# A change to a kernel

A Trainium2 kernel in raw Bass. Each change is traced through the code before it is run; then its result is given, and at the end why.

## The inputs

From the reference program:

~~~python
kernel_name = 'mk_xattn_ffn_d4_seqx_r4_f92e62'
~~~

The reference program's inputs, by name, type and shape:

~~~text
x: float32 [4, 1024, 256]
ctx_1024: float32 [4, 77, 256]
mask_1x1xSxS2_ik0: int32 [1, 1, 1024, 77]
L0_xattn_Wq: float32 [256, 256]
L0_xattn_bq: float32 [256]
L0_xattn_Wk: float32 [256, 256]
L0_xattn_bk: float32 [256]
L0_xattn_Wv: float32 [256, 256]
L0_xattn_bv: float32 [256]
L0_xattn_Wo: float32 [256, 256]
L0_xattn_bo: float32 [256]
L0_ffn_signatures_raw: float32 [64, 256]
L0_ffn_knot_values: float32 [8]
L0_ffn_temperature: float32 [1]
L0_ffn_compress_w1: float32 [256, 64]
L0_ffn_compress_b1: float32 [64]
L0_ffn_compress_w2: float32 [64, 2]
L0_ffn_compress_b2: float32 [2]
L0_ffn_spline_w1: float32 [64, 2, 16]
L0_ffn_spline_b1: float32 [64, 16]
L0_ffn_spline_w2: float32 [64, 16, 1]
L0_ffn_spline_b2: float32 [64, 1]
L0_ffn_directions: float32 [64, 256]
L0_ffn_norm_gamma: float32 [256]
L0_ffn_norm_beta: float32 [256]
L0_ffn_output_scale: float32 [1]
L1_xattn_Wq: float32 [256, 256]
L1_xattn_bq: float32 [256]
L1_xattn_Wk: float32 [256, 16]
L1_xattn_bk: float32 [16]
L1_xattn_Wv: float32 [256, 16]
L1_xattn_bv: float32 [16]
L1_xattn_Wo: float32 [256, 256]
L1_xattn_bo: float32 [256]
L1_ffn_router: float32 [256, 8]
L1_ffn_experts_gate: float32 [8, 256, 128]
L1_ffn_experts_up: float32 [8, 256, 128]
L1_ffn_experts_down: float32 [8, 128, 256]
L1_ffn_shared_gate: float32 [256, 256]
L1_ffn_shared_up: float32 [256, 256]
L1_ffn_shared_down: float32 [256, 256]
L2_xattn_w1_w: float32 [256, 256]
L2_xattn_w1_b: float32 [256]
L2_xattn_w2_w: float32 [256, 512]
L2_xattn_w2_b: float32 [256]
L2_ffn_group_centroids: float32 [8, 256]
L2_ffn_expert_centroids: float32 [32, 256]
L2_ffn_bias: float32 [32]
L2_ffn_wg: float32 [32, 256, 512]
L2_ffn_wu: float32 [32, 256, 512]
L2_ffn_wd: float32 [32, 512, 256]
L2_ffn_sg: float32 [256, 512]
L2_ffn_su: float32 [256, 512]
L2_ffn_sd: float32 [512, 256]
L3_xattn_w_out: float32 [256, 256]
L3_xattn_b_out: float32 [256]
L3_ffn_w1: float32 [1024, 256]
L3_ffn_conv_w: float32 [1024, 1, 3]
L3_ffn_conv_b: float32 [1024]
L3_ffn_w2: float32 [256, 1024]
~~~

## The kernel

This version passes the check below. Parts that the changes do not touch are left out, as marked.

~~~python
import concourse.bass as bass
from concourse import mybir
from contextlib import ExitStack
import numpy as np
f32 = mybir.dt.float32
bf16 = mybir.dt.bfloat16
i32 = mybir.dt.int32
u32 = mybir.dt.uint32
f32r = mybir.dt.float32r
ALU = mybir.AluOpType
ACT = mybir.ActivationFunctionType
AX = mybir.AxisListType.X
P = 128
B, S, D = 4, 1024, 256
# ... lines 15 to 19 left out
G = 2
TT = 4
TOK = TT * P
GT = G * TT
NT, NCL, TPC = 64, 8, 8
CH, GRID, KNOTS = 64, 16, 8
E1, DE = 8, 128
E2, G2, K2, HE = 32, 8, 4, 512
CAP = int(B * S / E2 * K2 * 1.25)
# ... lines 29 to 37 left out
NH = B * G
# ... lines 39 to 48 left out
class Sems:
    def __init__(self, nc, ctx):
        self.nc, self.ctx, self.all = nc, ctx, []
    def one(self, name):
        s = self.ctx.enter_context(self.nc.semaphore(name))
        self.all.append(s.num)
        return s
    def pair(self, name):
        return [self.one(f"{name}{g}") for g in range(G)]
# ... lines 58 to 69 left out
def build(nc, a, out):
    top = ExitStack()
    with top:
        x1 = nc.dram_tensor("x_after_l2", (B, S, D), f32, kind="Internal").ap()
        buf = nc.dram_tensor("expert_in", (E2 * CAP, D), f32, kind="Internal").ap()
        oute = nc.dram_tensor("expert_out", (E2 * CAP, D), f32, kind="Internal").ap()
        slots = nc.dram_tensor("slots", (B * G, P, TT * K2), u32, kind="Internal").ap()
        gates = nc.dram_tensor("gates", (B * G, P, TT * K2), f32, kind="Internal").ap()
        def sbt(name, shape, dt=f32, ctx=top):
            return ctx.enter_context(nc.sbuf_tensor(name, shape, dt))
        GP = [top.enter_context(nc.psum_tensor(f"GP{g}", [P, 1024], f32)) for g in range(G)]
# ... lines 81 to 91 left out
        xmid = nc.dram_tensor("x_after_l1_attention", (B, S, D), f32, kind="Internal").ap()
# ... lines 93 to 95 left out
        both = ExitStack()
# ... lines 97 to 112 left out
def bc_at(ap, axis, n):
    v = ap.unsqueeze(axis)
    shape = list(v.shape)
    shape[axis] = n
# ... lines 117 to 119 left out
        last = nc.tensor.matmul(out, lhs[l], rhs[r], start=start and n == 0, stop=stop and n == 2)
# ... lines 121 to 123 left out
def score_products(nc, SC, q, K, mask, identb):
# ... lines 125 to 128 left out
    for j in range(2):
        r = slice(j * P // 2, (j + 1) * P // 2)
        last = nc.tensor.matmul(o[j], q[r], K[r, 4 * j:4 * j + 4, 0:CTX], start=mask is None, stop=True)
# ... lines 132 to 140 left out
def attention_pe(nc, pe, T, sm, n, queries, qwait, Kbd, Vbd, SC, GP, ident, identb, mask, between=None):
# ... lines 142 to 173 left out
def attention_dve(nc, dve, T, sm, n, link, SC, between=None):
# ... lines 175 to 194 left out
def attention_act(nc, act, T, sm, n, GP, scale, between=None):
# ... lines 196 to 215 left out
def attention_pool(nc, pool, T, sm, n, between=None):
# ... lines 217 to 241 left out
    w["before"] = sb("before", [P, P], bf16)
    w["onesb"] = sb("onesb", [P, P], bf16)
    return w
NXA = 5
# ... lines 246 to 248 left out
def context_of(h):
    if h == -1:
        return 0
    return h // G + 1 if h % G == 0 and 0 < h // G + 1 < B else None
# ... lines 253 to 256 left out
def attention_units():
    units, at, after = [], {}, {}
    for h in range(NH + 2):
        for layer, half in ((0, h), (1, h - 2)):
            if 0 <= half < NH:
                for u in range(UNITS):
                    at[(h + 1) * PERIOD + (EARLY if layer and half >= NH - 2 else layer * UNITS) + u] = len(units)
                    units.append((layer, half, u))
                after[layer, half] = len(units)
    return units, at, after
UNIT, UNIT_AT, AFTER = attention_units()
def attention_layers(W, late_in, zero_in, last_out, xmid, nc, a, sbt, GP, SC, ident, identb, onesf, headof, blockhead, eps, x1, buf, oute, slots, gates, out):
    ctx = ExitStack()
    with ctx:
# ... lines 271 to 274 left out
        X = [sb(f"X{i}", [P, TT, D]) for i in range(NXA)]
# ... lines 276 to 283 left out
        router1, route2, iota32, count, ctxT, before, onesb = (W[n] for n in ("router1", "route2", "iota32", "count", "ctxT", "before", "onesb"))
# ... lines 285 to 322 left out
        ts = sb("ts", [P, TT, TPC, NCL])
# ... lines 324 to 329 left out
        with pre:
            sm = Sems(nc, pre)
            loaded, made, zeroed, vchain, pchain, tr, quant = (sm.one(n) for n in ("loaded", "made", "zeroed", "vchain", "pchain", "tr", "quant"))
            norm, rooted, cached, first_in = (sm.one(n) for n in ("norm", "rooted", "cached", "first_in"))
# ... lines 334 to 363 left out
            def _(sp):
# ... lines 365 to 368 left out
                first = [(ctxT[:, :, 0:CTX], ctxTv[0])] + [(X[g][:, :, :], xv[g]) for g in range(G)]
# ... lines 370 to 456 left out
        with rnd:
            sm_all = Sems(nc, rnd)
            (scores_ready, shifted, probs, rsum, pnorm, pt_psum, pt_ready, ot_psum, ot_ready, vchain, ctx_in,
# ... lines 460 to 464 left out
             y1_psum, x_done, k_psum, kcol_ready, vctx_ready, v4_psum, v4_taken, v_psum, v_taken, kbd0_ready, vbd0_ready, kv1_ready) = (
                sm_all.one("t_" + n) for n in (
# ... lines 467 to 475 left out
            x_in, x_out = ([sm_all.one(f"t_{n}{i}") for i in range(NXA)] for n in ("x_in", "x_out"))
# ... lines 477 to 482 left out
            with nc.Block() as block:
                @block.sync
                def _(sp):
                    def load(h):
                        if h >= NXA:
                            sp.wait_ge(x_out[h % NXA], 16 * (h // NXA))
                        sp.dma_start(X[h % NXA][:, :, :], xv[h]).then_inc(x_in[h % NXA], 16)
# ... lines 490 to 492 left out
                    def store(h):
                        sp.wait_ge(x_done, h + 1)
                        sp.dma_start(xmidv[h], X[h % NXA][:, :, :]).then_inc(x_out[h % NXA] if h < NH - 1 else last_out, 16)
# ... lines 496 to 504 left out
                    for h in range(-1, NH + 3):
                        if h >= G and h % G == 0 and h // G + 1 < B:
# ... lines 507 to 514 left out
                def _(pool):
# ... lines 516 to 520 left out
                    def add_row(h, row, ready, done):
                        pool.wait_ge(ready, h + 1)
                        x = X[h % NXA][:, :, :]
                        nc.gpsimd.tensor_tensor(x, x, bc_at(row[:, :], 1, TT), add).then_inc(done, 1)
                    def add_spline(h):
                        pool.wait_ge(scaled_g, h + 1)
                        x = X[h % NXA][:, :, :]
# ... lines 528 to 577 left out
                def _(act):
# ... lines 579 to 645 left out
                    for h in range(-1, NH + 3):
                        p, c1, c2, c = h + 1, h - 1, h - 2, context_of(h)
                        for s in range(PERIOD):
# ... lines 649 to 669 left out
                            if s == 1 and 0 <= c2 < NH:
                                apply(c2, rstd_c, XN[c2 % G], X[c2 % NXA], LN["c"], xn_c)
# ... lines 672 to 679 left out
                            if p < NH and s == query_slot(p, "apply"):
                                apply(p, rstd_p, XP, X[p % NXA], LN["p"], xn_p)
# ... lines 682 to 687 left out
                            if s == 14 and 0 <= h < NH:
                                apply(h, rstd_a, XN[h % G], X[h % NXA], LN["a"], xn_a)
# ... lines 690 to 698 left out
                def _(pe):
# ... lines 700 to 785 left out
                    def one_hot(h):
                        pe.wait_ge(oh_made, h + 1)
                        for t in range(TT):
                            last = nc.tensor.transpose(wide[0:NT, TOK + t * P:TOK + (t + 1) * P], ts[:, t, :, :].rearrange("p c l -> p (c l)"), ident[:, :])
                        last.then_inc(oh_psum, 1)
                    def look_up(h):
                        pe.wait_ge(oh_ready, h + 1)
                        for outs, cols, done in ((small, slice(D, D + SMALL), small_psum), (dirs, slice(0, D), dir_psum)):
                            for t in range(TT):
                                for n, half in enumerate((table_hi, table_lo)):
                                    last = nc.tensor.matmul(outs[t], ohT[:, t * P:(t + 1) * P], half[:, cols], start=n == 0, stop=n == 1)
                            last.then_inc(done, 1)
                    for h in range(-1, NH + 3):
                        p, c1, c2, c3, c = h + 1, h - 1, h - 2, h - 3, context_of(h)
                        for s in range(PERIOD):
# ... lines 801 to 829 left out
                            if s == 6 and 0 <= c1 < NH:
                                if c3 >= 0:
                                    pe.wait_ge(x_done, c3 + 1)
                                elif c2 >= 0:
# ... lines 834 to 861 left out
                def _(dve):
# ... lines 863 to 877 left out
                    def ln_stats(src, L, done):
                        for t in range(TT):
                            last = nc.vector.bn_stats(L["stats"][:, t, :], src[:, t, :])
                        link(last)
                        for t in range(TT):
                            last = nc.vector.bn_aggr(L["mv"][:, t, :], L["stats"][:, t, :])
# ... lines 884 to 916 left out
                    def cluster(h):
                        first_max(ohc)
                        link(tt(ts[:, :, :, :], sco[:, :, NCL:].rearrange("p t (c l) -> p t l c", l=TPC), bc_at(ohc[:, :, :], 2, TPC), ALU.mult))
                        nc.vector.reduce_sum(cls[:, :, :], ts[:, :, :, :], AX).then_inc(local_ready, 1)
# ... lines 921 to 923 left out
                    def pick_tile(h):
                        first_max(ohl)
                        tt(ts[:, :, :, :], bc_last(ohc[:, :, :], TPC), bc_at(ohl[:, :, :], 2, NCL), ALU.mult).then_inc(oh_made, 1)
# ... lines 927 to 950 left out
                    def add_first(h):
                        dve.wait_ge(y0_psum, h + 1)
                        dve.wait_ge(bias0_added, h + 1)
                        x = flat(X[h % NXA])
                        tt(x, x, mid[:, :], ALU.add).then_inc(y0_taken, 1)
                    def add_second(h):
                        dve.wait_ge(y1_psum, h + 1)
                        dve.wait_ge(bias1_added, h + 1)
                        x = flat(X[h % NXA])
# ... lines 960 to 965 left out
                    for h in range(-1, NH + 3):
                        p, c1, c2, c3, c = h + 1, h - 1, h - 2, h - 3, context_of(h)
                        for s in range(PERIOD):
# ... lines 969 to 989 left out
                            if p < NH and s == query_slot(p, "stats"):
                                if p >= G:
                                    dve.wait_ge(x_in[p % NXA], 16 * len(range(p % NXA + (NXA if p % NXA < G else 0), p + 1, NXA)))
                                ln_stats(X[p % NXA], LN["p"], var_p)
# ... lines 994 to 1008 left out
                            if s == 12 and 0 <= h < NH:
                                dve.wait_ge(y0_taken, h + 1)
                                ln_stats(X[h % NXA], LN["a"], var_a)
                            if s == 13 and 0 <= c1 < NH:
                                scale_by_gamma(c1)
                            if s == 15 and 0 <= c1 < NH:
                                dve.wait_ge(x2_ready, c1 + 1)
                                ln_stats(X[c1 % NXA], LN["c"], var_c)
# ... lines 1017 to 1029 left out
NX = 4
NRING = 3
LAG_DOWN = 2
LAST_I = B - 1
def slots_of(h):
    return SLOTS + (3 if h == NH + 1 else 0)
def ff_steps():
    steps, gate_up, down, pending = [], {}, {}, []
    for h in range(NH + 2):
        for s in range(slots_of(h)):
# ... lines 1040 to 1042 left out
            elif s in range(5, 9) and h <= NH:
                step = ("C", h - 2, s - 5) if 0 <= h - 2 else None
            elif h < NH:
# ... lines 1046 to 1052 left out
            elif pending:
# ... lines 1054 to 1085 left out
def feed_forward_layers(W, scattered, first_w, first_in, late_in, zero_in, last_out, xmid, nc, a, sbt, GP, SC, ident, identb, onesf, headof, blockhead, eps, x1, buf, oute, slots, gates, out):
    ctx = ExitStack()
    with ctx:
# ... lines 1089 to 1092 left out
        T = {}
        at = 0
        for name, k, copies in (("XS", TT, G), ("XT", KC, 1), ("QT", KC, 1), ("OT", KC, 1), ("X", TT, NX - G)):
# ... lines 1096 to 1109 left out
        X = tiles[0:G] + T["X"]
        ctxN = sb("ctxN", [CTXP, D])
        w1_2, w2_2, router1, route2, b1_2c, b2_2r, bias2r, iota32, count, ctxT, before, onesb = (
            W[n] for n in ("w1_2", "w2_2", "router1", "route2", "b1_2c", "b2_2r", "bias2r", "iota32", "count", "ctxT", "before", "onesb"))
# ... lines 1114 to 1120 left out
        eqg = two("eqg", [P, TT, G2, K2])
        LATE = SPLIT_AT["wsu2"]
        oh4, ohp = ([W["raw"][:, LATE + i * TT * K2 * E2:LATE + (i + 1) * TT * K2 * E2].rearrange("p (t k e) -> p t k e", t=TT, k=K2)
# ... lines 1124 to 1126 left out
        gk, keep, pos, slot = two("gk", [P, TT, K2]), two("keep", [P, TT, K2]), two("pos", [P, TT, K2]), two("slot", [P, TT, K2])
        slot_in, slot_out = two("slot_in", [P, TT, K2], u32), two("slot_out", [P, TT, K2], u32)
        far, place = two("far", [P, TT, K2]), two("place", [P, TT, K2])
# ... lines 1130 to 1132 left out
        with rnd:
# ... lines 1134 to 1139 left out
            split_high, vector_low, pool_low = (sm_all.one("f_" + n) for n in ("split_high", "vector_low", "pool_low"))
            gu_psum, silu_ready, h_mult, h_high, h_low, dn_psum, dn_taken, vchain, achain, ctx_in = (
                sm_all.one("f_" + n) for n in ("gu_psum", "silu_ready", "h_mult", "h_high", "h_low", "dn_psum", "dn_taken", "vchain", "achain", "ctx_in"))
            x_in, x_out = ([sm_all.one(f"f_{n}{i}") for i in range(NX)] for n in ("x_in", "x_out"))
            def nth(h):
                return h // G + 1
            with nc.Block() as block:
                @block.sync
                def _(sp):
                    for h in range(NX):
# ... lines 1150 to 1152 left out
                        sp.dma_start(X[h][:, :, :], xmidv[h]).then_inc(x_in[h], 16)
# ... lines 1154 to 1156 left out
                    for h in range(NH + 2):
                        if h >= 3 and h - 3 < NH:
                            c = h - 3
                            sp.wait_ge(dn_taken, TAKES[step_of("C", c, FFN2 - 1)])
                            sp.dma_start(x1v[c], X[c % NX][:, :, :]).then_inc(x_out[c % NX], 16)
                            if c + NX < NH:
# ... lines 1163 to 1165 left out
                                sp.dma_start(X[c % NX][:, :, :], xmidv[c + NX]).then_inc(x_in[c % NX], 16)
# ... lines 1167 to 1184 left out
                    sp.dma_start(x1v[c], X[c % NX][:, :, :]).then_inc(x_out[c % NX], 16)
# ... lines 1186 to 1188 left out
                    for g in range(G):
                        sp.wait_ge(sm["stored"][g], 32 * B)
                @block.gpsimd
                def _(pool):
# ... lines 1193 to 1196 left out
                    def add_bias(h):
                        g = h % G
                        pool.wait_ge(sm["xn_ready"][g], ln_no(h, 2))
                        x = X[h % NX][:, :, :]
                        nc.gpsimd.tensor_tensor(x, x, bc_at(b2_2r[:, :], 1, TT), ALU.add).then_inc(sm["x_bias"][g], 1)
                    def scatter(h, t, half):
                        g = h % G
                        if t == 0 and half == 0:
                            pool.wait_ge(sm["places_ready"][g], nth(h))
                        for k in range(half * (K2 // 2), (half + 1) * (K2 // 2)):
                            nc.gpsimd.indirect_dma_start(
                                buf[:, :], bass.IndirectOffsetOnAxis(ap=slot_in[g][:, t, k:k + 1], axis=0),
# ... lines 1209 to 1230 left out
                    for g in range(G):
                        pool.wait_ge(scattered[g], B * (16 * TT * K2))
                @block.scalar
                def _(act):
# ... lines 1235 to 1239 left out
                    def apply(h, which):
# ... lines 1241 to 1248 left out
                        if which == 3 and h >= 2:
                            act.wait_ge(scattered[g], (h // G) * (16 * TT * K2))
                        dst = T["XS"][g] if which == 3 else XN
                        for t in range(TT):
                            last = nc.scalar.activation(dst[:, t, :], X[h % NX][:, t, :], ACT.Identity, bias=T["nm"][g][:, t:t + 1],
# ... lines 1254 to 1368 left out
                def _(pe):
                    def gate_up(q):
# ... lines 1371 to 1386 left out
                        elif e < E1:
# ... lines 1388 to 1485 left out
                    for h in range(NH + 2):
                        b, c = h - 1, h - 2
                        for s in range(slots_of(h)):
# ... lines 1489 to 1499 left out
                            if s == 4 and 0 <= b < NH:
                                if c >= 0:
                                    pe.wait_ge(sm["r2_taken"][c % G], nth(c))
                                elif h < NH:
# ... lines 1504 to 1536 left out
                def _(dve):
                    link = Chain(dve, vchain)
                    tt, tsc, stt = nc.vector.tensor_tensor, nc.vector.tensor_scalar, nc.vector.scalar_tensor_tensor
                    def ln_stats(h, which):
                        g, x = h % G, X[h % NX]
                        if which == 1:
                            dve.wait_ge(x_in[h % NX], 16 * (h // NX + 1))
                        for t in range(TT):
                            last = nc.vector.bn_stats(T["stats"][g][:, t, :], x[:, t, :])
                        link(last)
                        for t in range(TT):
                            last = nc.vector.bn_aggr(T["mv"][g][:, t, :], T["stats"][g][:, t, :])
# ... lines 1549 to 1571 left out
                    def take(q):
                        kind, h, e = STEPS[q]
                        x = X[h % NX]
# ... lines 1575 to 1621 left out
                    def add_y(h):
# ... lines 1623 to 1625 left out
                        flat = X[h % NX][:, :, :].rearrange("p t d -> p (t d)")
# ... lines 1627 to 1636 left out
                    def route_groups(h):
# ... lines 1638 to 1648 left out
                        for j in range(K2):
# ... lines 1650 to 1670 left out
                    def route_picks(h):
                        g = h % G
                        for t in range(TT):
                            last = tt(oh4[g][:, t, :, :], bc_at(iota32[:, :], 1, K2), bc_last(idxf[g][:, t, 0:K2], E2), ALU.is_equal)
# ... lines 1675 to 1679 left out
                        tt(gk[g][:, :, :], top8[g][:, :, 0:K2], bc_last(top8[g][:, :, 0], K2), ALU.subtract).then_inc(sm["g_sub"][g], 1)
# ... lines 1681 to 1687 left out
                    def place_slots(h):
                        g = h % G
                        for t in range(TT):
                            last = tt(ohp[g][:, t, :, :], oh4[g][:, t, :, :], bc_at(Mf[g][:, t, :], 1, K2), ALU.mult)
# ... lines 1692 to 1695 left out
                        link(tsc(base, idxf[g][:, :, 0:K2], float(CAP), None, ALU.mult))
# ... lines 1697 to 1699 left out
                        if h >= 2:
                            dve.wait_ge(scattered[g], (h // G) * (16 * TT * K2))
# ... lines 1702 to 1708 left out
                        link(tt(gk[g][:, :, :], gk[g][:, :, :], bc_last(m1[g][:, :], K2), ALU.mult))
# ... lines 1710 to 1786 left out
def experts(first_w, first_in, nc, a, sbt, GP, SC, ident, identb, onesf, headof, blockhead, eps, x1, buf, oute, slots, gates, out):
    ctx = ExitStack()
    with ctx:
# ... lines 1790 to 1794 left out
        Xsp = [[sbt(f"X{part}_{i}", [P, KC, CAP], f32r, ctx) for part in ("hi", "lo")] for i in range(2)]
# ... lines 1796 to 1806 left out
        with rnd:
            sa = Sems(nc, rnd)
            t_psum, x_high, x_low, gu_psum, s_ready, h_mult, h_high, h_made, dn_psum, dn_taken, w_high, w_split = (
                sa.one("e_" + n) for n in ("t_psum", "x_high", "x_low", "gu_psum", "s_ready", "h_mult", "h_high", "h_made", "dn_psum",
                                           "dn_taken", "w_high", "w_split"))
            w_in, x_in, stored = sa.pair("e_w_in"), sa.pair("e_x_in"), sa.pair("e_stored")
            with nc.Block() as block:
                @block.sync
                def _(sp):
                    def load(j):
# ... lines 1817 to 1819 left out
                        sp.dma_start(rowsin[i][:, :, :], rowsv[j]).then_inc(x_in[i], 16)
# ... lines 1821 to 1837 left out
                def _(pe):
                    def transpose_rows(j):
                        pe.wait_ge(x_in[j % 2], 16 * (j // 2 + 1))
# ... lines 1841 to 1878 left out
                def _(act):
                    def weights_high(j, n):
                        if n == 0 and j == 0:
                            act.wait_ge(first_in, 16 * NW)
                        elif n == 0:
# ... lines 1884 to 1962 left out
            sa.rezero()
def layer_3(nc, a, sbt, GP, SC, ident, identb, onesf, headof, blockhead, eps, x1, buf, oute, slots, gates, out):
# ... lines 1965 to 1968 left out
    PICKS = 16 * TT * K2
    with ctx:
# ... lines 1971 to 1974 left out
        T = {}
# ... lines 1976 to 1986 left out
        ctxT = sb("ctxT3", [P, KC, CTXP])
        ctxrows = sb("ctxrows", [P, BLK, D])
        pieces = []
        for h in range(HH):
            r0, end = h * CTXP, h * CTXP + CTX
            while r0 < end:
                n = min(end - r0, P - r0 % P)
                pieces.append((r0 // P, r0 % P, r0 - h * CTXP, n))
                r0 += n
        CTX_IN = 16 * (1 + len(pieces))
        Kbd = [sb(f"Kbd3_{c}", [P, HH, CTXP]) for c in range(KC)]
        Vbd = [sb(f"Vbd3_{k}", [P, KC, P]) for k in range(BLK)]
        maskb = two("maskb", [P, TT, CTX], bf16)
        so, gk3 = two("so", [P, TT, K2], u32), two("gk3", [P, TT, K2])
        am, sx, isx = two("am", [P, TT]), two("sx", [P, TT]), two("isx", [P, TT])
        XQ = [[sb(f"XQ{part}_{g}", [P, KC, TOK], f32r) for part in ("hi", "lo")] for g in range(G)]
        X = [two(f"X3{i}", [P, TT, D]) for i in range(2)]
        Z = two("Z", [P, S])
        maski = [z[:, 0:TT * CTX].bitcast(i32).rearrange("p (t k) -> p t k", k=CTX) for z in Z]
        SL = sb("SL", [P, NHC, S])
        SQ = sb("SQ", [P, NHC, S], bf16)
        diag = [SL[:, HALF + 2 * g:HALF + 2 * g + 2, :].rearrange("p k n -> p (k n)").rearrange("p (i n) -> p i n", n=P) for g in range(G)]
        picked = two("picked", [P, TT, K2, D])
        S2B = T["PT"][1][:, :, :, :].rearrange("p a b c -> p (a b c)")[:, 0:S]
        magic = sb("magic", [P, 1])
        amh, am2, s2, os2 = sb("amh", [P, BT, NHC]), sb("am2", [P, BT]), sb("s2", [P, BT]), sb("os2", [P, BT])
# ... lines 2013 to 2018 stand in the diff
        ctxTv = a["ctx_T"].rearrange("b (k p) n -> b p k n", p=P)
        slotv, gatev = slots.rearrange("(b g) p n -> b g p n", g=G), gates.rearrange("(b g) p n -> b g p n", g=G)
        def keys_and_values(eng):
            for c in range(KC):
                eng.tensor_tensor(Kbd[c][:, :, :], bc_at(ctxT[:, c, :], 1, HH), bc_last(headof[:, :], CTXP), ALU.mult)
            for j in range(BLK):
                last = eng.tensor_tensor(Vbd[j][:, :, :].rearrange("p c (h d) -> p c h d", d=DH),
                                         ctxrows[:, j, :].rearrange("p (c h d) -> p c h d", c=KC, d=DH),
                                         bc_at(bc_last(blockhead[:, j, :], DH), 1, KC), ALU.mult)
            return last
        rnd = ExitStack()
        with rnd:
            sa = Sems(nc, rnd)
            sm = {n: sa.pair("l3_" + n) for n in ATTENTION_SEMS + (
                "x_in", "x_out", "gates_in", "slots_in", "var1_ready", "sd1_ready", "rstd1_ready", "xn1_ready",
                "var2_ready", "sd2_ready", "rstd2_ready", "xn2_ready", "xt_psum", "xt_ready",
                "y_psum", "y_taken", "xqt_psum", "sx_ready", "xr_ready", "xq_ready", "xq_high", "xq_low", "h_psum", "z0_ready", "z_ready", "s_ready",
                "am_ready", "tile_psum", "tile_taken", "s2_psum", "s2_ready", "q_ready", "o_psum", "o_ready",
                "diag_ready", "c_psum", "c_taken", "x_bias")}
# ... lines 2038 to 2049 stand in the diff
                            sp.wait_ge(sm["diag_ready"][g], c)
                        sp.dma_start(gk3[g][:, :, :].rearrange("p t k -> p (t k)"), gatev[c, g]).then_inc(sm["gates_in"][g], 16)
                    def context_of_batch(c):
                        if c == 0:
                            sp.wait_ge(padded, 1)
                        elif c == 1:
                            sp.wait_ge(prepared, 1)
                        else:
                            sp.wait_ge(kv_ready, c - 1)
                        sp.dma_start(ctxT[:, :, 0:CTX], ctxTv[c]).then_inc(ctx_in, 16)
                        for j, p0, c0, n in pieces:
                            sp.dma_start(ctxrows[p0:p0 + n, j, :], a["ctx"][c, c0:c0 + n, :]).then_inc(ctx_in, 16)
                    def tokens_of_batch(g, c):
                        if c >= 2:
                            sp.wait_ge(sm["x_out"][g], 16 * (c - 1))
                        sp.dma_start(X[c % 2][g][:, :, :], x1v[c, g]).then_inc(sm["x_in"][g], 16)
                    def store(g, c):
                        sp.wait_ge(sm["o_ready"][g], c + 1)
                        sp.dma_start(ov[c, g], X[c % 2][g][:, :, :]).then_inc(sm["x_out"][g], 16)
                    for g in range(G):
                        slots_of_batch(g, 0)
                    loads = [(w1f, chunks(a["L3_w1_T"])), (w2f, chunks(a["L3_w2_T"])), (wo3[:, :, :], chunks(a["L3_wo_T"])),
                             (bo3r[:, :], rows(a["L3_bo"])), (cwc[:, :, :], a["L3_cw_col"]), (cbc[:, :], a["L3_cb_col"])]
                    for dst, src in loads:
                        sp.dma_start(dst, src).then_inc(loaded, 16)
                    for g in range(G):
                        sp.dma_start(maski[g][:, :, :], a["mask"].rearrange("a b (g t p) k -> (a b g) p t k", g=G, p=P)[g]).then_inc(mask_in, 16)
# ... lines 2077 to 2082 left out
                        slots_of_batch(g, 1)
                    for g in range(G):
                        gates_of_batch(g, 1)
                    context_of_batch(1)
                    for b in range(B):
                        for g in range(G):
                            if b:
                                store(g, b - 1)
                        for g in range(G):
                            if b + 1 < B:
                                tokens_of_batch(g, b + 1)
                        if b + 2 < B:
                            for g in range(G):
                                gates_of_batch(g, b + 2)
                            for g in range(G):
                                slots_of_batch(g, b + 2)
                            context_of_batch(b + 2)
                    for g in range(G):
                        store(g, B - 1)
                    for g in range(G):
                        sp.wait_ge(sm["x_out"][g], 16 * B)
                @block.gpsimd
                def _(pool):
                    def gathers(c, first, last):
                        for i in range(first, last):
                            g, t, k = i // (TT * K2), i // K2 % TT, i % K2
# ... lines 2109 to 2117 stand in the diff
                    gathers(1, 0, AHEAD)
                    for b in range(B):
                        def after_unit(v):
                            if v < G:
                                x = X[b % 2][v][:, :, :]
                                pool.wait_ge(sm["xn1_ready"][v], b + 1)
                                nc.gpsimd.tensor_tensor(x, x, bc_at(bo3r[:, :], 1, TT), ALU.add).then_inc(sm["x_bias"][v], 1)
                            if b == 0:
                                n = (EACH - AHEAD) // UNITS
                                gathers(1, AHEAD + n * v, AHEAD + n * (v + 1))
                            elif b + 1 < B:
                                gathers(b + 1, EACH // 2 + 2 * v, EACH // 2 + 2 * (v + 1))
                        attention_pool(nc, pool, T, sm, b, after_unit)
                        if b + 1 < B:
                            for g in range(G):
                                pool.wait_ge(sm["ot_psum"][g], UNITS * (b + 1))
                            pool.wait_ge(ctx_in, CTX_IN * (b + 2))
                            keys_and_values(nc.gpsimd).then_inc(kv_ready, 1)
                        if b + 2 < B:
                            for h in range(NHC):
# ... lines 2138 to 2144 stand in the diff
                        act.wait_ge(sm[f"var{i}_ready"][g], b + 1)
                        nc.scalar.activation(T[f"sd{i - 1}"][g][:, :], T[f"mv{i - 1}"][g][:, :, 1], ACT.Sqrt, bias=eps[:, :]).then_inc(sm[f"sd{i}_ready"][g], 1)
                    def apply(g, b, i):
                        act.wait_ge(sm[f"rstd{i}_ready"][g], b + 1)
                        if i == 2:
                            act.wait_ge(sm["xt_psum"][g], b + 1)
                        elif b:
                            act.wait_ge(sm["xqt_psum"][g], b)
                        x = X[b % 2][g]
                        for t in range(TT):
                            last = nc.scalar.activation(T["XN"][g][:, t, :], x[:, t, :], ACT.Identity, bias=T[f"nm{i - 1}"][g][:, t:t + 1],
                                                        scale=T[f"rstd{i - 1}"][g][:, t:t + 1])
                        last.then_inc(sm[f"xn{i}_ready"][g], 1)
                    def take_xt(g, b):
                        act.wait_ge(sm["xt_psum"][g], b + 1)
                        nc.scalar.activation(T["XT"][g][:, :, :].rearrange("p k n -> p (k n)"), GP[g][:, :], ACT.Copy).then_inc(sm["xt_ready"][g], 1)
                    def gates_on_diagonal(c, first, n):
                        for i in range(first, first + n):
                            g, i = i // (TT * K2), i % (TT * K2)
                            if i == 0:
                                act.wait_ge(sm["gates_in"][g], 16 * (c + 1))
                            last = nc.scalar.activation(diag[g][:, i, :], ident[:, :], ACT.Copy, scale=gk3[g][:, i // K2, i % K2:i % K2 + 1])
                            if i == TT * K2 - 1:
                                last.then_inc(sm["diag_ready"][g], 1)
                    def scale_up(g, b):
                        act.wait_ge(sm["sx_ready"][g], b + 1)
# ... lines 2171 to 2177 left out
                    gates_on_diagonal(0, 0, G * TT * K2)
# ... lines 2179 to 2184 left out
                    for b in range(B):
                        def after_slot(slot):
                            if b + 1 < B and slot in range(2, 10):
# ... lines 2188 to 2193 left out
                        if b + 1 < B:
# ... lines 2195 to 2197 left out
                        if b + 1 < B:
                            root(1, b + 1, 1)
                        for g in range(G):
                            act.wait_ge(sm["xqt_psum"][g], b + 1)
                            nc.scalar.activation(XQ[g][0][:, :, :].rearrange("p k n -> p (k n)"), GP[g][:, :], ACT.Copy).then_inc(sm["xq_high"][g], 1)
                        for h in range(NHC):
                            act.wait_ge(sm["h_psum"][h % 2], b * HALF + h // 2 + 1)
                            if b or h >= 2:
                                act.wait_ge(sm["s_ready"][h % 2], b * HALF + h // 2)
                            nc.scalar.activation(Z[h % 2][:, :], SC[h % 2][:, :], ACT.Identity, bias=cbc[:, h:h + 1], scale=cwc[:, h, 1:2])\
                                .then_inc(sm["z0_ready"][h % 2], 1)
                            if h:
                                silu(b, h - 1)
                        silu(b, NHC - 1)
                        if b + 1 < B:
                            for g in range(G):
                                apply(g, b + 1, 1)
                        for g in range(G):
                            act.wait_ge(sm["s2_psum"][g], b + 1)
                            nc.scalar.activation(S2B[:, g * TOK:(g + 1) * TOK], SC[g][:, 0:TOK], ACT.Copy).then_inc(sm["s2_ready"][g], 1)
                        if b + 1 < B:
                            for g in range(G):
                                take_xt(g, b + 1)
                @block.tensor
                def _(pe):
                    def transposes(g, done):
                        for c in range(KC):
                            for t in range(TT):
# ... lines 2226 to 2238 stand in the diff
                            last = nc.tensor.matmul(o, T["OT"][g][:, k, t * P:(t + 1) * P], wo3[:, k, :], start=k == 0, stop=k == KC - 1)
                        return last
                    def second_product(g, b):
                        pe.wait_ge(sm["q_ready"][g], b + 1)
                        for t in range(TT):
                            for h in range(NHC):
                                last = nc.tensor.matmul(GP[g][:, t * D:(t + 1) * D], SQ[:, h, (g * TT + t) * P:(g * TT + t + 1) * P], w2q[:, h, :],
                                                        start=h == 0, stop=h == NHC - 1)
                        last.then_inc(sm["o_psum"][g], 1)
                    def first_product(b, h):
                        for n in range(G):
                            if h == 0:
                                pe.wait_ge(sm["xq_low"][n], b + 1)
                            for k in range(KC):
                                for i, x in enumerate(XQ[n]):
                                    last = nc.tensor.matmul(SC[h % 2][:, n * TOK:(n + 1) * TOK], w1q[:, k, h * P:(h + 1) * P], x[:, k, :],
                                                            start=k == 0 and i == 0, stop=k == KC - 1 and i == 1)
                        last.then_inc(sm["h_psum"][h % 2], 1)
                    def turn(b, h):
                        n = b * HALF + h // 2
                        pe.wait_ge(sm["s_ready"][h % 2], n + 1)
                        if n:
                            pe.wait_ge(sm["tile_taken"][h % 2], n)
                        for tile in range(BT):
                            last = nc.tensor.transpose(GP[h % 2][:, tile * P:(tile + 1) * P], SL[:, h, tile * P:(tile + 1) * P], ident[:, :])
                        last.then_inc(sm["tile_psum"][h % 2], 1)
# ... lines 2265 to 2272 left out
                    for g in range(G):
                        combine(g, 0)
                    for g in range(G):
                        pe.wait_ge(sm["xn1_ready"][g], 1)
                        transposes(g, "xt_psum")
                    for b in range(B):
                        if b:
                            pe.wait_ge(kv_ready, b)
                        def within(slot):
                            if b and slot < G:
                                second_product(slot, b - 1)
                            if b and slot == LAG:
                                for g in range(G):
                                    pe.wait_ge(sm["o_ready"][g], b)
                            if slot >= UNITS:
                                t = slot - UNITS
                                for g in range(G):
                                    pe.wait_ge(sm["shifted"][g], UNITS * (b + 1))
                                    pe.wait_ge(sm["ot_ready"][g], UNITS * b + TT + t + 1)
                                    project_out(g, t)
                        attention_pe(nc, pe, T, sm, b, T["XT"], queries_in(b), Kbd, Vbd, SC, GP, ident, identb, lambda g, t: maskb[g][:, t, :], within)
                        for g in range(G):
                            pe.wait_ge(sm["ot_ready"][g], UNITS * (b + 1))
                            project_out(g, TT - 1).then_inc(sm["y_psum"][g], 1)
                        if b + 1 < B:
                            for g in range(G):
# ... lines 2299 to 2305 stand in the diff
                            pe.wait_ge(sm["y_taken"][g], b + 1)
                        for h in range(NHC + 2):
                            if h >= 2:
                                pe.wait_ge(sm["z_ready"][h % 2], b * HALF + h // 2)
                            if h < NHC:
                                first_product(b, h)
                            if h >= 2:
                                turn(b, h - 2)
                        for g in range(G):
                            pe.wait_ge(sm["am_ready"][g], b + 1)
                            for t in range(TT):
                                last = nc.tensor.transpose(SC[g][:, t * P:(t + 1) * P], bc(s2[:, g * TT + t:g * TT + t + 1], [P, P]), ident[:, :])
                            last.then_inc(sm["s2_psum"][g], 1)
                        if b + 1 < B:
                            for g in range(G):
                                pe.wait_ge(sm["xn1_ready"][g], b + 2)
                                transposes(g, "xt_psum")
                    for g in range(G):
                        second_product(g, B - 1)
                @block.vector
                def _(dve):
                    link = Chain(dve, vchain)
                    tt, tsc, stt = nc.vector.tensor_tensor, nc.vector.tensor_scalar, nc.vector.scalar_tensor_tensor
                    def ln_stats(g, b, i):
                        x = X[b % 2][g]
                        for t in range(TT):
                            last = nc.vector.bn_stats(T[f"stats{i - 1}"][g][:, t, :], x[:, t, :])
                        link(last)
                        for t in range(TT):
                            last = nc.vector.bn_aggr(T[f"mv{i - 1}"][g][:, t, :], T[f"stats{i - 1}"][g][:, t, :])
                        last.then_inc(sm[f"var{i}_ready"][g], 1)
                    def ln_rstd(g, b, i):
                        dve.wait_ge(sm[f"var{i}_ready"][g], b + 1)
                        dve.wait_ge(sm[f"sd{i}_ready"][g], b + 1)
                        r, w, mv = T[f"rstd{i - 1}"][g], T[f"nw{i - 1}"][g], T[f"mv{i - 1}"][g]
                        link(nc.vector.reciprocal(r[:, :], T[f"sd{i - 1}"][g][:, :]))
                        link(stt(w[:, :], mv[:, :, 1], EPS, r[:, :], ALU.add, ALU.mult))
                        link(stt(w[:, :], w[:, :], -0.5, r[:, :], ALU.mult, ALU.mult))
                        link(stt(r[:, :], w[:, :], 1.5, r[:, :], ALU.add, ALU.mult))
# ... lines 2345 to 2354 stand in the diff
                        link(nc.vector.tensor_reduce(am[g][:, :], T["XN"][g][:, :, :], AX, ALU.max, apply_absolute_value=True))
                        link(tsc(am[g][:, :], am[g][:, :], 1e-5, None, ALU.max))
                        link(nc.vector.reciprocal(sx[g][:, :], am[g][:, :]))
                        tsc(sx[g][:, :], sx[g][:, :], 127.0, None, ALU.mult).then_inc(sm["sx_ready"][g], 1)
                        link(tsc(isx[g][:, :], am[g][:, :], 1.0 / 127.0, wm1[:, :], ALU.mult, ALU.mult))
                    def add_output(g, b):
                        dve.wait_ge(sm["o_psum"][g], b + 1)
                        for t in range(TT):
# ... lines 2363 to 2368 stand in the diff
                    for g in range(G):
                        for i in range(NPR):
                            nc.vector.memset(T[f"PR{i}"][g][:, :, :], 0.0)
                    dve.wait_ge(mask_in, 16 * G)
                    for g in range(G):
                        nc.vector.tensor_scalar(maskb[g][:, :, :], maski[g][:, :, :], 0.0, -1e20, ALU.is_equal, ALU.mult)
                    dve.wait_ge(loaded, 16 * 6)
                    nc.vector.tensor_reduce(part[:, 0:1], w1f.rearrange("p k n -> p (k n)"), AX, ALU.add, apply_absolute_value=True)
                    nc.vector.tensor_reduce(part[:, 1:2], w2f.rearrange("p k n -> p (k n)"), AX, ALU.add, apply_absolute_value=True)\
                        .then_inc(summed, 1)
                    dve.wait_ge(total, 1)
                    for i, wm in enumerate((wm1, wm2)):
                        link(nc.vector.tensor_scalar(wm[:, :], SC[0][:, i:i + 1], 1.0 / (D * DHID), 1e-5, ALU.mult, ALU.max))
                        link(nc.vector.reciprocal(ws[:, i:i + 1], wm[:, :]))
                    for i, (w, q) in enumerate(((w1f, w1q[:, :, :]), (w2f, w2q[:, :, :]))):
                        link(nc.vector.tensor_scalar(w, w, ws[:, i:i + 1], MAGIC, ALU.mult, ALU.add))
                        link(nc.vector.tensor_scalar(w, w, MAGIC, -1.0, ALU.subtract, ALU.max))
                        link(nc.vector.tensor_scalar(q, w, 1.0, None, ALU.min))
# ... lines 2387 to 2393 stand in the diff
                        def after_slot(slot):
                            if b and slot == LAG:
                                for g in range(G):
                                    add_output(g, b - 1)
                        attention_dve(nc, dve, T, sm, b, link, SC, after_slot)
                        for g in range(G):
                            dve.wait_ge(sm["y_psum"][g], b + 1)
                            x = X[b % 2][g][:, :, :].rearrange("p t d -> p (t d)")
                            dve.wait_ge(sm["x_bias"][g], b + 1)
                            tt(x, x, SC[g][:, :], ALU.add).then_inc(sm["y_taken"][g], 1)
                            dve.wait_ge(sm["y_taken"][g], b + 1)
                            ln_stats(g, b, 2)
                        for g in range(G):
                            ln_rstd(g, b, 2)
                        if b + 1 < B:
                            take_combined(0, b + 1)
                        for g in range(G):
                            quantise(g, b)
                        if b + 1 < B:
                            take_combined(1, b + 1)
                        for g in range(G):
                            dve.wait_ge(sm["xr_ready"][g], b + 1)
                            for t in range(TT):
                                xn = T["XN"][g][:, t, :]
                                last = tsc(xn, xn, MAGIC, isx[g][:, t:t + 1], ALU.subtract, ALU.mult)
                            last.then_inc(sm["xq_ready"][g], 1)
                        if b + 1 < B:
# ... lines 2421 to 2439 left out
                        for g in range(G):
                            s = slice(g * TT, (g + 1) * TT)
# ... lines 2442 to 2446 left out
                        for g in range(G):
                            tok = slice(g * TOK, (g + 1) * TOK)
# ... lines 2449 to 2454 left out
                    for g in range(G):
                        add_output(g, B - 1)
            sa.rezero()
# ... lines 2458 to 2482 left out
def kernel(**inputs):
# ... lines 2484 to 2495 left out
    out = nc.dram_tensor("out", (B, S, D), _mybir.dt.float32, kind="ExternalOutput").ap()
# ... lines 2497 to 2499 left out
~~~

## The check

Each version is built for the chip and then run in the instruction-level simulator with its race detector on. The run must end, and the outputs must be finite and agree with the reference within bounds. A version can fail by a data race, a semaphore race, a deadlock, NaN or inf, wrong values, a read of memory that it has not written, or a refusal by the build. The simulator fills memory that was never written with NaN and refuses most reads of bytes that still belong to an earlier tile.

## Change 1, to the kernel above

~~~diff
--- before.py
+++ after.py
@@ -2013,6 +2013,7 @@
         part, ws = sb("part", [P, 2]), sb("ws", [P, 2])
         w1f = SL[:, 0:KC, :]
         w2f = SL[:, KC:KC + 2, :].rearrange("p a b -> p (a b)").rearrange("p (k d) -> p k d", d=D)
+        TILE_PICKS = 16 * K2
         gathered = [ctx.enter_context(nc.semaphore(f"gathered{g}")) for g in range(G)]
         x1v = x1.rearrange("b (g t p) d -> b g p t d", g=G, p=P)
         ov = out.rearrange("b (g t p) d -> b g p t d", g=G, p=P)
@@ -2038,12 +2039,16 @@
             vchain, ctx_in, kv_ready, loaded, summed, total, padded, mask_in, prepared = (
                 sa.one("l3_" + n) for n in ("vchain", "ctx_in", "kv_ready", "loaded", "summed", "total", "padded", "mask_in",
                                             "prepared"))
+            tile_in = [[sa.one(f"l3_tile_in{g}{t}") for t in range(TT)] for g in range(G)]
             with nc.Block() as block:
                 @block.sync
                 def _(sp):
                     def slots_of_batch(g, c):
-                        if c:
-                            sp.wait_ge(gathered[g], PICKS * c)
+                        if c == 1:
+                            for t in range(TT):
+                                sp.wait_ge(tile_in[g][t], TILE_PICKS)
+                        elif c:
+                            sp.wait_ge(gathered[g], PICKS * (c - 1))
                         sp.dma_start(so[g][:, :, :].rearrange("p t k -> p (t k)"), slotv[c, g]).then_inc(sm["slots_in"][g], 16)
                     def gates_of_batch(g, c):
                         if c:
@@ -2109,9 +2114,10 @@
                             if t == 0 and k == 0:
                                 pool.wait_ge(sm["slots_in"][g], 16 * (c + 1))
                                 if c:
-                                    pool.wait_ge(sm["c_psum"][g], c)
+                                    pool.wait_ge(sm["c_psum"][g], 2 + c - 1)
                             nc.gpsimd.indirect_dma_start(picked[g][:, t, k, :], None, oute[:, :],
-                                                         bass.IndirectOffsetOnAxis(ap=so[g][:, t, k:k + 1], axis=0)).then_inc(gathered[g], 16)
+                                                         bass.IndirectOffsetOnAxis(ap=so[g][:, t, k:k + 1], axis=0))\
+                                .then_inc(gathered[g] if c else tile_in[g][t], 16)
                     EACH = G * TT * K2
                     AHEAD = EACH // 4
                     gathers(0, 0, EACH)
@@ -2138,7 +2144,7 @@
                                 pool.wait_ge(sm["s_ready"][h % 2], b * HALF + h // 2 + 1)
                                 gathers(b + 2, 2 * h, 2 * h + 2)
                     for g in range(G):
-                        pool.wait_ge(gathered[g], PICKS * B)
+                        pool.wait_ge(gathered[g], PICKS * (B - 1))
                 @block.scalar
                 def _(act):
                     def root(g, b, i):
@@ -2226,13 +2232,19 @@
                                 last = nc.tensor.transpose(GP[g][:, c * TOK + t * P:c * TOK + (t + 1) * P], T["XN"][g][:, t, c * P:(c + 1) * P], ident[:, :])
                         last.then_inc(sm[done][g], 1)
                     def combine(g, c):
-                        pe.wait_ge(gathered[g], PICKS * (c + 1))
+                        if c:
+                            pe.wait_ge(gathered[g], PICKS * c)
                         pe.wait_ge(sm["diag_ready"][g], c + 1)
                         for t in range(TT):
+                            if c == 0:
+                                pe.wait_ge(tile_in[g][t], TILE_PICKS)
                             for k in range(K2):
                                 last = nc.tensor.matmul(GP[g][:, t * D:(t + 1) * D], diag[g][:, t * K2 + k, :], picked[g][:, t, k, :],
                                                         start=k == 0, stop=k == K2 - 1)
-                        last.then_inc(sm["c_psum"][g], 1)
+                            if c == 0 and t % 2:
+                                last.then_inc(sm["c_psum"][g], 1)
+                        if c:
+                            last.then_inc(sm["c_psum"][g], 1)
                     def project_out(g, t):
                         o = SC[g][:, t * D:(t + 1) * D]
                         for k in range(KC):
@@ -2299,7 +2311,7 @@
                                 combine(g, b + 1)
                         for g in range(G):
                             if b + 1 < B:
-                                pe.wait_ge(sm["c_taken"][g], b + 2)
+                                pe.wait_ge(sm["c_taken"][g], b + 1)
                             pe.wait_ge(sm["xq_ready"][g], b + 1)
                             transposes(g, "xqt_psum")
                         for g in range(G):
@@ -2345,10 +2357,10 @@
                         stt(T[f"nm{i - 1}"][g][:, :], mv[:, :, 0], -1.0, r[:, :], ALU.mult, ALU.mult).then_inc(sm[f"rstd{i}_ready"][g], 1)
                     def take_combined(g, c):
                         dve.wait_ge(sm["x_in"][g], 16 * (c + 1))
-                        dve.wait_ge(sm["c_psum"][g], c + 1)
+                        dve.wait_ge(sm["c_psum"][g], 2 + c)
                         x = X[c % 2][g][:, :, :].rearrange("p t d -> p (t d)")
                         tt(x, x, GP[g][:, :], ALU.add).then_inc(sm["c_taken"][g], 1)
-                        dve.wait_ge(sm["c_taken"][g], c + 1)
+                        dve.wait_ge(sm["c_taken"][g], c)
                         ln_stats(g, c, 1)
                     def quantise(g, b):
                         dve.wait_ge(sm["xn2_ready"][g], b + 1)
@@ -2363,6 +2375,20 @@
                             x = X[b % 2][g][:, t, :]
                             last = stt(x, GP[g][:, t * D:(t + 1) * D], os2[:, g * TT + t:g * TT + t + 1], x, ALU.mult, ALU.add)
                         last.then_inc(sm["o_ready"][g], 1)
+                    def take_first(g):
+                        dve.wait_ge(sm["x_in"][g], 16)
+                        x = X[0][g]
+                        for half in range(2):
+                            ts = slice(half * TT // 2, (half + 1) * TT // 2)
+                            dve.wait_ge(sm["c_psum"][g], half + 1)
+                            xs = x[:, ts, :].rearrange("p t d -> p (t d)")
+                            link(tt(xs, xs, GP[g][:, half * 2 * D:(half + 1) * 2 * D], ALU.add))
+                            for t in range(ts.start, ts.stop):
+                                last = nc.vector.bn_stats(T["stats0"][g][:, t, :], x[:, t, :])
+                            link(last)
+                            for t in range(ts.start, ts.stop):
+                                last = nc.vector.bn_aggr(T["mv0"][g][:, t, :], T["stats0"][g][:, t, :])
+                        last.then_inc(sm["var1_ready"][g], 1)
                     nc.vector.memset(ctxrows[:, :, :], 0.0)
                     nc.vector.memset(ctxT[:, :, :], 0.0).then_inc(padded, 1)
                     nc.vector.memset(magic[:, :], MAGIC)
@@ -2387,7 +2413,7 @@
                     dve.wait_ge(ctx_in, CTX_IN)
                     keys_and_values(nc.vector).then_inc(prepared, 1)
                     for g in range(G):
-                        take_combined(g, 0)
+                        take_first(g)
                     for g in range(G):
                         ln_rstd(g, 0, 1)
                     for b in range(B):
~~~

### Trace

1. Hunks in order.
 - 2013: `TILE_PICKS = 16 * K2` = 64.
 - 2038: eight new semaphores `tile_in[g][t]`; `slots_of_batch` waits on them for c = 1, and on `gathered[g]` at `PICKS * (c - 1)` for c >= 2.
 - 2109: `gathers` waits for `c_psum` at `2 + c - 1`, and increments `tile_in[g][t]` for c = 0, `gathered[g]` otherwise.
 - 2138: final Pool wait becomes `PICKS * (B - 1)`.
 - 2226: `combine` waits per tile for c = 0 and increments `c_psum` twice; for c >= 1, once.
 - 2299: PE wait on `c_taken` becomes `b + 1`.
 - 2345: `take_combined` waits on `c_psum` at `2 + c` and `c_taken` at `c`.
 - 2363: new `take_first(g)` over GP[g], X[0][g], stats0, mv0.
 - 2387: `take_first` replaces `take_combined(g, 0)`.

2. Gather counts for c = 0. `gathers(0, 0, EACH)` runs i = 0..31. With K2 = 4, i = 0..3 is g 0 t 0, i = 4..7 is g 0 t 1, i = 12..15 is g 0 t 3, and i = 16 starts g 1. Each `tile_in[g][t]` receives four increments of 16, so 64, equal to TILE_PICKS. Can a later DMA fill a partial count? The Trainium skill's DMA page warns that two DMAs sharing a semaphore can satisfy an intermediate value. Here the wait is for the full total of all four, and no c >= 1 gather touches `tile_in`, because of `gathered[g] if c else tile_in[g][t]`. Closed.

3. Gather counts for c >= 1. PICKS = 16*4*4 = 256. Batch 1 brings `gathered[g]` to 256, batch 2 to 512, batch 3 to 768. `combine(g, c)` waits `PICKS * c`: 256, 512, 768. The last Pool wait is 256*3 = 768. Can batch c+1 gathers mix into the wait for c? `gathers(c + 1)` at t = 0, k = 0 waits `c_psum` for combine(c), which itself sits behind the full `gathered` count. They cannot overlap.

4. `so[g]` reuse. `slots_of_batch(g, 1)` overwrites `so[g]` after all four `tile_in[g][t]` reach 64, so all 16 reading gathers are complete. For c = 2 it waits 256 (batch 1 complete); for c = 3, 512. The gathers of c wait `slots_in[g]` at 16*(c+1), unchanged. Does SP form a cycle? It waits on g 0 and g 1 gathers of batch 0, which Pool issues entirely before `gathers(1, 0, AHEAD)`. That call, i = 0..7 on g 0, waits `slots_in[0]` >= 32 and `c_psum[0]` >= 2. The first needs batch 0 gathers, the second PE's combine(0, 0). No cycle.

5. `c_psum` counts. In combine(g, 0), `if c == 0 and t % 2` fires at t = 1 and t = 3, giving 1 and 2. Batch 1 gives 3, batch 2 gives 4, batch 3 gives 5. Gathers for c = 1 wait 2, c = 2 wait 3, c = 3 wait 4: each is the end of combine(c-1), so `picked[g]` is free. `take_combined(g, c)` waits 2 + c: 3, 4, 5. These match. `last` at t = 1 is the k = 3 matmul; the Trainium skill's TensorE page says matmuls complete in program order, so the earlier ones are covered.

6. PSUM banks. GP[g] is 1024 fp32 columns, two 2 KiB banks. Tile t uses columns 256t..256t+255, so tiles 0 and 1 are in the first bank and 2 and 3 in the second. `take_first` half 0 reads `half * 2 * D:(half + 1) * 2 * D` = 0:512 after `c_psum` >= 1, while PE may be writing 512:1024. Does that collide? The PSUM page of the Trainium skill makes the conflict one of bank and quadrant; the banks differ. Half 1 reads 512:1024 after count 2. The `start=k == 0` matmul of tile 2 clears bits only in the second bank. Tile 1's start clears bank 0's bits when tile 0 is already summed, and nothing is added to tile 0 later. Closed.

7. Data flow in `take_first`. `ts` is slice(0, 2) then slice(2, 4), since `half * TT // 2` is 0 and 2. `xs` is [P, 512], as is the GP slice. The add has one PSUM input and an SBUF output, legal for VectorE. `x_in[g]` >= 16 is the same wait as before for c = 0. Is the following bn_stats reading x stale? `link(tt(...))` is the same ordering device used between bn_stats and bn_aggr, and `link(last)` stands before bn_aggr again. Chain's body is left out, but its printed use carries every dependent pair. Half 0's bn_aggr carries no link; half 1's add touches x[:, 2:4] and GP columns 512 on, stats slots 2 and 3, mv slots 2 and 3, all disjoint.

8. `var1_ready`. Only the last bn_aggr increments it, once per g, so it is 1 after batch 0, as `ln_stats` left it. Are half 0's mv values complete? VectorE is a strict FIFO, and the linked adds and stats of half 1 lie between. `ln_rstd(g, 0, 1)` waits `var1_ready` and `sd1_ready` at 1. Closed.

9. `c_taken`. Batch 0 no longer increments it. `take_combined(g, 1)` brings it to 1, then 2, 3. Its own wait is `c`: 1, 2, 3, correct. PE before the xqt transposes waits `b + 1`: b = 0 gives 1, b = 2 gives 3; b = 3 does not wait. Each is the take of combine(b+1), so GP[g] is free. DVE calls `take_combined(0, b + 1)` before quantise and `take_combined(1, b + 1)` before the `xr_ready` waits, so the count arrives.

10. GP[g] after batch 0. Its next writer is `transposes(g, "xt_psum")`, behind `xn1_ready` >= 1. That follows apply, `rstd1_ready`, `var1_ready`, and so the linked adds of both halves. The missing `c_taken` increment for c = 0 leaves no gap here.

11. `diag` reuse. Batch 1's diagonals must not overwrite those combine(g, 0) reads. The printed ACT lines carry no `c_psum` wait; lines 2188 to 2193 are left out. ACT's batch 0 apply comes through `var1_ready`, which follows `c_psum` = 2, and take_xt follows `xt_psum`, which PE issues after both combines. That chain is as strong as before. Any `c_psum` or `c_taken` use in left-out lines cannot be judged.

12. Semaphores. Eight more join `sa`. The printed list holds 38 pairs and nine singles, besides ATTENTION_SEMS, against the 256 on the core, of which some are reserved. The total cannot be formed, but a growth of eight is small. `sa.rezero()` now covers `tile_in`, while `gathered` is held outside `sa`. Are the increments finished by then? PE has waited every `tile_in` to its final value 64 inside the block and no later DMA increments them. The body of `rezero` is left out.

13. Weighing. Every shifted count agrees from first to last trip: gathers, slots, `c_psum`, `c_taken`. The riskiest new access is the VectorE read of GP[g] columns 0:512 while PE writes tiles 2 and 3; `dve.wait_ge(sm["c_psum"][g], half + 1)` with the bank split closes it. The residue is left-out users of the changed counts and the clearing of `tile_in`. The forecast is a pass.

Verdict before the run: it passes the check (chance of passing: 87 in 100).

### Result

The version passed the check. It also gave the right result on a Trainium2 chip.

## Why change 1 passed

A near version failed with a data race:

~~~text
PsumBankConflict: PSUM bank conflict (core 0): DVE READ(GP0) and the earlier PE WRITE(GP0) both use PSUM bank 0, partitions 0-31, and nothing orders them: the earlier instruction is PE instruction #11381 and engine DVE is only synchronized with PE instructions through #11377.
Prior Instruction I-27451 :  PE Matmult out=[dt.float32@GP0_set+256:[[1024, 128], [1, 256]]] in=[dt.float32@picked_0_set+1792:[[4096, 128], [1, 256]], dt.float32@SL_set+4992:[[8192, 128], [1, 128]]] start_tensor_calc=False stop_tensor_calc=True tile_size=(128, 128) tile_position=(0, 0)  update:S[l3_c_psum0]++1
[cut]
~~~

From that version to this one (the hunks that bear on the fault; 2 others are left out):

~~~diff
--- before.py
+++ after.py
@@ -2242,5 +2242,5 @@
                                 last = nc.tensor.matmul(GP[g][:, t * D:(t + 1) * D], diag[g][:, t * K2 + k, :], picked[g][:, t, k, :],
                                                         start=k == 0, stop=k == K2 - 1)
-                            if c == 0:
+                            if c == 0 and t % 2:
                                 last.then_inc(sm["c_psum"][g], 1)
                         if c:
@@ -2379,10 +2379,14 @@
                         dve.wait_ge(sm["x_in"][g], 16)
                         x = X[0][g]
-                        for t in range(TT):
-                            dve.wait_ge(sm["c_psum"][g], t + 1)
-                            link(tt(x[:, t, :], x[:, t, :], GP[g][:, t * D:(t + 1) * D], ALU.add))
-                            last = nc.vector.bn_stats(T["stats0"][g][:, t, :], x[:, t, :])
+                        for half in range(2):
+                            ts = slice(half * TT // 2, (half + 1) * TT // 2)
+                            dve.wait_ge(sm["c_psum"][g], half + 1)
+                            xs = x[:, ts, :].rearrange("p t d -> p (t d)")
+                            link(tt(xs, xs, GP[g][:, half * 2 * D:(half + 1) * 2 * D], ALU.add))
+                            for t in range(ts.start, ts.stop):
+                                last = nc.vector.bn_stats(T["stats0"][g][:, t, :], x[:, t, :])
                             link(last)
-                            last = nc.vector.bn_aggr(T["mv0"][g][:, t, :], T["stats0"][g][:, t, :])
+                            for t in range(ts.start, ts.stop):
+                                last = nc.vector.bn_aggr(T["mv0"][g][:, t, :], T["stats0"][g][:, t, :])
                         last.then_inc(sm["var1_ready"][g], 1)
                     nc.vector.memset(ctxrows[:, :, :], 0.0)
~~~

The place that could most easily break is the VectorE read of `GP[g]` while PE is still combining batch 0. `GP[g]` has 1024 fp32 columns, two 2 KiB banks, and a tile takes 256 of them, so tiles 0 and 1 share the first bank and tiles 2 and 3 the second.

`if c == 0 and t % 2:` increments `c_psum` only after tile 1 and after tile 3. `dve.wait_ge(sm["c_psum"][g], half + 1)` then lets VectorE read columns 0:512 or 512:1024 only when PE has finished that whole bank, so PE's remaining writes are in the other one.

The near version incremented after every tile and waited `t + 1`. Its message names the pair: a DVE read of GP0 against PE #11381, which writes `GP0_set+256`, tile 1, in bank 0. DVE was synchronized only through #11377, four matmuls earlier, which is the end of tile 0 with K2 = 4. The columns were disjoint, but the bank was shared.

The deciding rule is in the message, and the Trainium skill's PSUM page agrees: two engines collide on a bank and 32-partition quadrant even at disjoint columns. The near version on the chip: not run.

The trace in hindsight. The forecast was right. Step 6 decided it: it placed tiles 0 and 1 in one bank and 2 and 3 in the other, and matched each half's wait to the end of a bank, which is exactly what the near version lacked. The shifted counts recount correctly: 3, 4, 5 for `take_combined`, 256, 512, 768 for `gathered`. Step 7 rested on the unseen body of `Chain`, step 11 on the left-out ACT lines around `gates_on_diagonal`, and step 12 on the unseen `rezero`. The pass settles those doubts for the simulator, and the chip run gave the right result.

To carry over. When a wait on a whole PSUM result is split so that another engine reads parts early, check that each part ends on a 2 KiB bank boundary; disjoint columns within one bank and quadrant still conflict.
